# A change to a kernel

A Trainium2 kernel in raw Bass. Each change is traced through the code before it is run; then its result is given, and at the end why.

## The inputs

The reference program's inputs, by name, type and shape:

~~~text
x: float32 [4, 256, 256]
ctx_512: float32 [4, 64, 64]
g_xattn: float32 [4]
g_ffn: float32 [4]
L0_xattn_Wq: float32 [2048, 256]
L0_xattn_w_kc_q: float32 [16, 128, 192]
L0_xattn_w_kc_kv: float32 [16, 128, 64]
L0_xattn_W_qr: float32 [16, 192, 64]
L0_xattn_W_kr: float32 [16, 64, 64]
L0_xattn_Wo: float32 [256, 2048]
L0_ffn_gate_w: float32 [16, 256]
L0_ffn_gate_b: float32 [16]
L0_ffn_w1: float32 [16, 176, 256]
L0_ffn_b1: float32 [16, 176]
L0_ffn_w2: float32 [16, 256, 176]
L0_ffn_b2: float32 [16, 256]
L0_ffn_w3: float32 [16, 176, 256]
L0_ffn_b3: float32 [16, 176]
L0_ffn_ws1: float32 [352, 256]
L0_ffn_bs1: float32 [352]
L0_ffn_ws2: float32 [256, 352]
L0_ffn_bs2: float32 [256]
L0_ffn_ws3: float32 [352, 256]
L0_ffn_bs3: float32 [352]
L1_xattn_Wq: float32 [2048, 256]
L1_xattn_w_kc_q: float32 [16, 128, 192]
L1_xattn_w_kc_kv: float32 [16, 128, 64]
L1_xattn_W_qr: float32 [16, 192, 64]
L1_xattn_W_kr: float32 [16, 64, 64]
L1_xattn_Wo: float32 [256, 2048]
L1_ffn_w1: float32 [1024, 256]
L1_ffn_b1: float32 [1024]
L1_ffn_w2: float32 [256, 1024]
L1_ffn_b2: float32 [256]
L2_xattn_Wq: float32 [256, 256]
L2_xattn_Wkv_expand: float32 [512, 64]
L2_xattn_Wout: float32 [256, 256]
L2_ffn_weight: float32 [256, 256]
L2_ffn_bias: float32 [256]
L3_xattn_Wq: float32 [256, 256]
L3_xattn_Wkv_expand: float32 [512, 64]
L3_xattn_Wout: float32 [256, 256]
L3_ffn_gate_w: float32 [256, 8]
L3_ffn_w_gate_up: float32 [8, 256, 1024]
L3_ffn_w_down: float32 [8, 512, 256]
L3_ffn_shared_gate_up: float32 [256, 1024]
L3_ffn_shared_down: float32 [512, 256]
~~~

## The kernel

This version passes the check below. Parts that the changes do not touch are left out, as marked.

~~~python
from contextlib import ExitStack
import numpy as np
import concourse.bass as bass
from concourse import mybir
P = 128
F32 = mybir.dt.float32
F32R = mybir.dt.float32r
BF16 = mybir.dt.bfloat16
I32 = mybir.dt.int32
ALU = mybir.AluOpType
ACT = mybir.ActivationFunctionType
AX = mybir.AxisListType.X
B, S, D = 4, 256, 256
L, DC = 64, 64
T = B * S // P
TB = S // P
KD = D // P
H = 16
NP = H // 2
HALF = B * S // 2
MAGIC = 12582912.0
MASKED = -2.0 ** 127
E3, TOP3, HID3 = 8, 2, 512
# ... lines 24 to 39 left out
PAIR_END = O_WO + 2 * D
# ... lines 41 to 47 left out
F_END = F_WO + 2 * D
VW = 34
class Count:
    def __init__(self, sem):
        self.sem, self.n, self.grow = sem, 0, None
# ... lines 53 to 56 left out
    def wait(self, eng, n=None):
# ... lines 58 to 65 left out
def mm3(pe, out, a, b, first=True, last=True):
    pe.matmul(out, a[0], b[0], start=first, stop=False)
    pe.matmul(out, a[0], b[1], start=False, stop=False)
    return pe.matmul(out, a[1], b[0], start=False, stop=last)
def program(nc, A, out, DR):
    with ExitStack() as top:
        phase = [""]
        def sbuf(ctx, name, shape, dt=F32):
            return ctx.enter_context(nc.sbuf_tensor(phase[0] + name, shape, dt))
        def kept(ctx, name, shape, dt=F32):
            return ctx.enter_context(nc.sbuf_tensor(phase[0] + name, shape, dt, side="right"))
        def split(ctx, name, shape):
            return sbuf(ctx, name + "_hi", shape, F32R), sbuf(ctx, name + "_lo", shape, F32R)
        def psum(ctx, name, shape, dt=F32):
            return ctx.enter_context(nc.psum_tensor(phase[0] + name, shape, dt))
        used = []
        def sem(ctx, name):
            used.append(nc.alloc_semaphore(phase[0] + name))
            return used[-1]
# ... lines 85 to 128 left out
        def norm(ctx, tag, banks, rooted=0, normalised=0):
# ... lines 130 to 135 left out
            def half(j):
                return slice(j // 2 * HALF, j // 2 * HALF + HALF)
# ... lines 138 to 171 left out
        def latent_rope(Y, AT):
            with ExitStack() as ctx:
# ... lines 174 to 199 left out
                FOLDED = TR[:, :, :].rearrange("p a n -> p (a n)")[:, 0:3 * B * L]
# ... lines 201 to 209 left out
                def half(j):
                    return slice(j // 2 * HALF, j // 2 * HALF + HALF)
                SECTIONS = (slice(O_WQ, O_KR), slice(O_KR, O_CK), slice(O_CK, PAIR_END))
                w_in = sem(ctx, "w_in")
# ... lines 214 to 640 left out
                    def _(act):
                        for n in range(B * ROUNDS):
                            b, r = divmod(n, ROUNDS)
                            act.wait_ge(z_ps, n + 1)
                            if b >= 2:
                                act.wait_ge(out_ps, TB * (b - 1))
                            act.activation(Z[0][:, b % 2, 2 * r * D:2 * (r + 1) * D], ZP[:, n % 4, :], ACT.Copy).then_inc(z_hi, 1)
                        early_root(act, measured, rooted)
# ... lines 649 to 711 left out
                    def _(pool):
                        pool.memset(AF[:, :, :, :].rearrange("p a j n -> p (a j n)"), 0.0).then_inc(padded, 1)
                        pool.tensor_tensor(KVF[:, :], KV[0][0:DC, :].bitcast(F32), KV[1][0:DC, :].bitcast(F32), ALU.add).then_inc(kv_whole, 1)
                        for i in range(scattered, TILES0):
                            scatter(pool, i)
                        for t in range(T):
                            pool.wait_ge(taken[t // (T // 2)], 32)
                            pool.tensor_tensor(XN[:, t, :], SUM[:, t, :], XN[:, t, :], ALU.add).then_inc(whole, 1)
# ... lines 720 to 815 left out
        def attend(tag, GS, values, gate, scale, causal, ahead, WT, ASUM):
            with ExitStack() as ctx:
# ... lines 818 to 842 left out
                with nc.Block() as block:
                    if ahead:
                        @block.sync
                        def _(sp):
                            fetch_ahead(sp, ahead, fetched)
# ... lines 848 to 925 left out
                    def _(pool):
                        for t in range(T):
                            pool.wait_ge(ssum, 2 * t + 2)
                            if t >= 2:
                                pool.wait_ge(turned, t - 1)
                            pool.tensor_tensor(wide(PROB[:, t % 2, :]), wide(DIFF[:, t % 2, :]), SM[:, t % 2, 2, :].unsqueeze(2).broadcast_to((P, H, L)), ALU.mult).then_inc(normed, 1)
                    @block.vector
                    def _(dve):
                        def z_low(n):
                            b, r = divmod(n, ROUNDS)
                            at = slice(2 * r * D, 2 * (r + 1) * D)
# ... lines 937 to 957 left out
                        for i in range(T + 2):
# ... lines 959 to 967 left out
                            if 1 <= i <= T:
                                at = (i - 1) % 2
                                dve.wait_ge(at_hi, i)
                                dve.tensor_tensor(AT[1][:, at, :], flat(TR), AT[0][:, at, :].bitcast(F32), ALU.subtract).then_inc(at_lo, 1)
# ... lines 972 to 978 stand in the diff
                KB = split(ctx, "KB", [P, B, 2, 512])
                QT = split(ctx, "QT", [P, 2, B * S])
# ... lines 981 to 1010 left out
                def spread(dst, src):
                    return (dst.rearrange("p (h l) -> p h l", h=8), src.bitcast(F32).unsqueeze(1).broadcast_to((P, 8, L)),
                            MASKH[:, :].unsqueeze(2).broadcast_to((P, 8, L)), ALU.mult)
                def keys_at(b, j):
                    return slice(j * B * L + b * L, j * B * L + (b + 1) * L)
                with nc.Block() as block:
                    if following:
                        @block.sync
                        def _(sp):
                            next_weights["load"](sp)
# ... lines 1021 to 1026 stand in the diff
                        for j in range(2):
                            c = 2 * B * L + j * P
                            last = mm3(pe, TR[:, 0, j * B * L:(j + 1) * B * L].rearrange("p (b l) -> p b l", b=B), (CWS[0][:, c:c + P], CWS[1][:, c:c + P]), latent)
                        last.then_inc(kv_ps, 1)
                        for b in range(B):
                            twice = [part[:, 2 * b * L:2 * (b + 1) * L] for part in CWS]
                            c = 2 * B * L + D
                            last = mm3(pe, VBANK[b // 2][:, (b % 2) * D:(b % 2 + 1) * D], twice, (CWS[0][:, c:c + D], CWS[1][:, c:c + D]))
# ... lines 1035 to 1037 left out
                        for u in range(4):
                            half, j = divmod(u, 2)
                            pe.wait_ge(nrm["ready"], 2 * (half + 1))
# ... lines 1041 to 1111 left out
                    def _(act):
# ... lines 1113 to 1124 left out
                        for u in range(4):
                            half, j = divmod(u, 2)
                            act.wait_ge(q_ps, u + 1)
                            act.activation(QT[0][:, j, half * HALF:(half + 1) * HALF], QBANK[u], ACT.Copy).then_inc(q_hi, 1)
                        for i in range(STEPS):
# ... lines 1130 to 1135 left out
                            if 2 <= i:
# ... lines 1137 to 1140 left out
                                act.activation(CTS[:, t % 2, :], OP[:, 0:D], ACT.Copy).then_inc(ct_out, 1)
# ... lines 1142 to 1147 left out
                    def _(pool):
# ... lines 1149 to 1154 left out
                        if following:
                            pool.wait_ge(fetched, 32)
                            pool.wait_ge(kv_ps, 3)
                            pool.tensor_copy(CWS[0][:, :], CW[:, :]).then_inc(w_split, 1)
                            pool.wait_ge(w_split, 1)
                            pool.tensor_tensor(CWS[1][:, :], CW[:, :], CWS[0][:, :].bitcast(F32), ALU.subtract).then_inc(w_split, 1)
                            pool.wait_ge(q_ps, 4)
# ... lines 1162 to 1167 stand in the diff
                        dve.wait_ge(k_hi, 1)
                        dve.tensor_tensor(KL[:, :], TR[:, 0, :], KH[:, :].bitcast(F32), ALU.subtract).then_inc(k_lo, 1)
# ... lines 1170 to 1175 left out
                        for u in range(4):
                            half, j = divmod(u, 2)
                            at = slice(half * HALF, (half + 1) * HALF)
                            dve.wait_ge(q_hi, u + 1)
                            dve.tensor_tensor(QT[1][:, j, at], QBANK[u], QT[0][:, j, at].bitcast(F32), ALU.subtract).then_inc(q_lo, 1)
                        def shift(t):
# ... lines 1182 to 1186 left out
                            dve.tensor_tensor(wide(E[:, t % 4, :]), wide(scores(t)), SM[:, t % 2, 0, :].unsqueeze(2).broadcast_to((P, H, L)), ALU.subtract).then_inc(shifted, 1)
# ... lines 1188 to 1212 left out
        def ternary(gate, WT, ASUM, ahead, split_ahead):
            NF = 8
            with ExitStack() as ctx:
# ... lines 1216 to 1221 left out
                HF = sbuf(ctx, "HF", [P, 2, HALF])
                HS = split(ctx, "HS", [P, NF, B * S])
                UP = psum(ctx, "UP", [P, 4, 512])
                NB = psum(ctx, "NB", [P, 4, 512])
# ... lines 1226 to 1228 left out
                CW, QO, CWS, WQ, VB = split_ahead
# ... lines 1230 to 1233 left out
                up_done, gelu_done, h_hi, h_lo = (sem(ctx, s) for s in ("up_done", "gelu_done", "h_hi", "h_lo"))
                down_done, added, stats = sem(ctx, "down_done"), sem(ctx, "added"), sem(ctx, "stats")
                measured, rooted = sem(ctx, "measured"), sem(ctx, "first_roots")
                CHUNKS = [(half, f) for half in range(2) for f in range(NF)]
# ... lines 1238 to 1240 left out
                with nc.Block() as block:
                    @block.sync
                    def _(sp):
                        sp.dma_start(B1[:, :], A["f1_b1"]).then_inc(b_in, 16)
                        sp.dma_start(B2[:, :], A["f1_b2"]).then_inc(b_in, 16)
                        fetch_ahead(sp, ahead, fetched)
# ... lines 1247 to 1326 left out
                    def _(pe):
# ... lines 1328 to 1331 left out
                        def up(n):
                            half, f = CHUNKS[n]
# ... lines 1334 to 1343 left out
                            last.then_inc(up_done, 1)
                        def down(t):
# ... lines 1346 to 1355 left out
                            last.then_inc(down_done, 1)
                        for n in range(FIRST):
                            up(n)
                        for t in range(T):
                            down(t)
                            for n in range(FIRST + 2 * t, min(FIRST + 2 * t + 2, 2 * NF)):
                                up(n)
                        keep_busy(pe, UP[:, 0, :], 14)
        def rounded(dve, count, dst, tmp, src, inv):
            count.inc(dve.tensor_scalar(tmp, src, inv, MAGIC, ALU.mult, ALU.add))
            count.wait(dve)
# ... lines 1367 to 1372 stand in the diff
            WQ = sbuf(ctx, "WQ8", [P, KD, D], BF16)
            WM = sbuf(ctx, "WM", [P, 4, KD])
            WMH = sbuf(ctx, "WMH", [P, KD], F32R)
            WML = sbuf(ctx, "WML", [P, KD])
            IDENTR = sbuf(ctx, "IDENTR", [P, P], F32R)
            WSC = split(ctx, "WSC", [P, KD, P])
            BI = sbuf(ctx, "BI", [P, D])
            BIG = sbuf(ctx, "BIG", [P, D])
            loaded, wst = sem(ctx, "int8_loaded"), Count(sem(ctx, "int8_weight_steps"))
            def load(sp):
                sp.dma_start(WF[:, :, :], A["f2_w"].rearrange("(k p) d -> p k d", p=P)).then_inc(loaded, 16)
                sp.dma_start(BI[:, :], A["f2_bias"]).then_inc(loaded, 16)
                sp.wait_ge(loaded, 32)
            def greatest(dve):
                dve.wait_ge(loaded, 32)
# ... lines 1388 to 1408 left out
        def int8(gate, ahead, prepared):
            WQ, IDENTR, WSC, BIG = prepared
            with ExitStack() as ctx:
# ... lines 1412 to 1432 left out
                with nc.Block() as block:
                    @block.sync
                    def _(sp):
                        fetch_ahead(sp, ahead, fetched)
                    @block.gpsimd
                    def _(pool):
                        pool.wait_ge(x_ready, 2)
                        pool.tensor_tensor(X[:, 4:8, :], X[:, 4:8, :], BIG[:, :].unsqueeze(1).broadcast_to((P, 4, D)), ALU.add).then_inc(bias_added, 1)
                        for t in range(T):
                            pool.wait_ge(ysteps, t + 1)
                            if t == 0:
                                pool.wait_ge(bias_first, 1)
                            if t == 4:
                                pool.wait_ge(bias_added, 1)
                            pool.tensor_tensor(X[:, t, :], X[:, t, :], YS[:, t % 4, :], ALU.add).then_inc(added, 1)
                    @block.scalar
                    def _(act):
                        nrm["deviation"](act)
                        act.wait_ge(wt_ps, 1)
                        act.activation(WQT[:, :, :].rearrange("p k o -> p (k o)"), WP[:, :], ACT.Copy).then_inc(wt_ready, 1)
                        for h in range(2):
                            act.wait_ge(xt_ps, h + 1)
                            act.activation(XQT[:, :, h * HALF:(h + 1) * HALF], TP[:, h, :].rearrange("p (k n) -> p k n", k=KD), ACT.Copy).then_inc(xt_sb, 1)
                        early_root(act, measured, rooted)
# ... lines 1457 to 1493 left out
                    def _(pe):
# ... lines 1495 to 1513 left out
                        for t in range(T):
# ... lines 1515 to 1518 left out
                                last = pe.matmul(OP[:, t % 4, 0:D], XQT[:, k, t * P:(t + 1) * P], WQT[:, k, :], start=k == 0, stop=k == KD - 1)
# ... lines 1520 to 1531 stand in the diff
                HF = sbuf(ctx, "HF", [P, HID3])
                HT = sbuf(ctx, "HT", [P, 2, HID3])
                XB = sbuf(ctx, "XB", [P, NB, ROW])
                XTB = sbuf(ctx, "XTB", [P, 2, D])
# ... lines 1536 to 1545 left out
                CMP = sbuf(ctx, "CMP", [P, 2, T * E * E])
# ... lines 1547 to 1556 left out
                EI = sbuf(ctx, "EI", [P, NT], I32)
                GU = psum(ctx, "GU", [P, 2, 512])
                DN = psum(ctx, "DN", [P, 2, 512])
                HP = psum(ctx, "HP", [P, 512])
# ... lines 1561 to 1566 stand in the diff
                steps = Count(sem(ctx, "norm_steps"))
                logits_ps, r_shift, r_exp = sem(ctx, "logits_in_psum"), sem(ctx, "router_shifted"), sem(ctx, "router_exp")
                route = Count(sem(ctx, "router_steps"))
                tri_ready, chosen, counted = sem(ctx, "tri_ready"), sem(ctx, "chosen"), sem(ctx, "counted")
                slots_ready, weights_ready, experts_ready = sem(ctx, "slots_ready"), sem(ctx, "weights_ready"), sem(ctx, "experts_ready")
                ids_set, copied = sem(ctx, "ids_set"), sem(ctx, "rows_copied")
                scattered, rows_in = sem(ctx, "scattered"), [sem(ctx, f"rows_in_{j}") for j in range(NB)]
                up_done, silu_done, h_full, h_turned, h_out = (sem(ctx, s) for s in ("up_done", "silu_done", "h_full", "h_turned", "h_out"))
                x_turned, x_out, down_done = sem(ctx, "x_turned"), sem(ctx, "x_out"), sem(ctx, "down_done")
                shared_added, y_ready = sem(ctx, "shared_added"), sem(ctx, "y_ready")
                stored, summed = sem(ctx, "stored"), sem(ctx, "summed")
                NBANK = (GU[:, 0, :], GU[:, 1, :], DN[:, 0, :], DN[:, 1, :])
                ITEMS = T + NT
# ... lines 1580 to 1585 stand in the diff
                    @block.sync
                    def _(sp):
                        sp.dma_start(RW[:, :, :], A["f3_router"]).then_inc(small_in, 16)
                        sp.dma_start(BEFORE[:, :], A["before8"]).then_inc(small_in, 16)
# ... lines 1590 to 1599 stand in the diff
                            sp.dma_start(XB[:, i % NB, :], DR["rows3"][i * P:(i + 1) * P, :]).then_inc(rows_in[i % NB], 16)
                            if i == NB - 1:
                                sp.wait_ge(shared_added, T)
# ... lines 1603 to 1605 left out
                    def _(pool):
                        pool.memset(ONEB[:, :], 1.0).then_inc(tri_ready, 1)
                        pool.memset(CHOSEN[:, :, :].rearrange("p t e -> p (t e)"), 0.0).then_inc(tri_ready, 1)
                        pool.wait_ge(ids_in, 16)
# ... lines 1610 to 1615 stand in the diff
                        pool.wait_ge(slots_ready, 1)
                        for k in range(2):
                            for t in range(T):
                                pool.indirect_dma_start(DR["rows3"][:, :], bass.IndirectOffsetOnAxis(ap=SLOT[:, k, t:t + 1], axis=0),
                                                        XE[:, k, t, :], None).then_inc(scattered, 16)
                        pool.wait_ge(stored, 16)
                        for i in range(NT):
# ... lines 1623 to 1625 left out
                            pool.indirect_dma_start(out[:, :], bass.IndirectOffsetOnAxis(ap=XB[:, i % NB, D:D + 1].bitcast(I32), axis=0),
                                                    YB[:, i % 3, :], None, bounds_check=B * S - 1, oob_is_err=False, compute_op=ALU.add).then_inc(summed, 16)
                        pool.wait_ge(summed, 16 * NT)
# ... lines 1629 to 1654 stand in the diff
                            tiles = slice(T // 2 * h, T // 2 * (h + 1))
                            if h == 1:
# ... lines 1657 to 1659 left out
                            for t in range(T // 2 * h, T // 2 * (h + 1)):
                                dve.tensor_scalar(XE[:, 0, t, 0:D], X[:, t, :], MOM[:, t, 0:1], RSTD[:, t:t + 1],
                                                  ALU.subtract, ALU.mult).then_inc(xn_ready, 1)
                        for j in (1, 3):
                            dve.wait_ge(xt_turned, j + 1)
                            dve.tensor_copy(XTF[:, 1, half(j)], NBANK[j]).then_inc(xt_b, 1)
# ... lines 1666 to 1672 left out
                        dve.tensor_tensor(PR[:, 0, :, :], LOG, row(0), ALU.subtract).then_inc(r_shift, 1)
# ... lines 1674 to 1685 left out
                        def rank():
                            eq2 = CMP[:, 1, :].rearrange("p (t n) -> p t n", t=T)
                            did(dve.tensor_tensor(eq2, eq2, BEFORE[:, :].unsqueeze(1).broadcast_to((P, T, E * E)), ALU.mult))
                            did(dve.tensor_tensor(CMP[:, 0, :], CMP[:, 0, :], CMP[:, 1, :], ALU.add))
                            did(dve.tensor_reduce(PR[:, 1, :, :].rearrange("p t e -> p (t e)"), CMP[:, 0, :].rearrange("p (n j) -> p n j", j=E), AX, ALU.add))
                            dve.wait_ge(tri_ready, 3)
                            dve.tensor_scalar(CHOSEN[:, 0:T, :], PR[:, 1, :, :], float(TOP3), None, ALU.is_lt).then_inc(chosen, 1)
                        def weigh():
                            did(dve.scalar_tensor_tensor(out=PR[:, 3, :, :], in0=PR[:, 1, :, :], scalar=float(TOP3), in1=PR[:, 2, :, :], op0=ALU.is_lt, op1=ALU.mult))
                            did(dve.tensor_reduce(SM[:, 3, :], PR[:, 3, :, :], AX, ALU.add))
                            did(dve.reciprocal(SM[:, 4, :], SM[:, 3, :]))
                            did(dve.tensor_tensor(PR[:, 3, :, :], PR[:, 3, :, :], row(4), ALU.mult))
                            did(dve.tensor_scalar(PR[:, 3, :, :], PR[:, 3, :, :], GATE[:, gate:gate + 1], None, ALU.mult))
                            for k in range(2):
                                route.inc(dve.scalar_tensor_tensor(out=WEIGHTS[:, k, :, :], in0=PR[:, 1, :, :], scalar=float(k), in1=PR[:, 3, :, :], op0=ALU.is_equal, op1=ALU.mult))
                            route.wait(dve)
                            dve.tensor_reduce(XE[:, :, :, D + 1:D + 2].rearrange("p k t o -> p k (t o)"), WEIGHTS[:, :, :, :], AX, ALU.add).then_inc(weights_ready, 1)
                        def place():
# ... lines 1704 to 1706 left out
                            did(dve.tensor_scalar(TE[:, 2, :], TE[:, 1, :], MAGIC, None, ALU.subtract))
# ... lines 1708 to 1715 left out
                        def owners():
                            did(dve.tensor_tensor(TE[:, 3, :], TE[:, 0, :], TE[:, 2, :], ALU.add))
# ... lines 1718 to 1727 stand in the diff
                            if n >= T + 2:
                                dve.wait_ge(up_done, n - 1)
                            dve.tensor_copy(XTB[:, n % 2, :], XP[:, 0:D]).then_inc(x_out, 1)
                        def finish(n):
                            dve.wait_ge(down_done, n + 1)
                            src = DN[:, n % 2, 0:D]
                            if n < T:
                                dve.scalar_tensor_tensor(out=X[:, n, :], in0=src, scalar=GATE[:, gate:gate + 1], in1=X[:, n, :], op0=ALU.mult, op1=ALU.add).then_inc(shared_added, 1)
                            else:
                                i = n - T
# ... lines 1738 to 1752 stand in the diff
                        for j in range(4):
                            pe.wait_ge(xn_ready, T // 2 * (j // 2 + 1))
                            for q in range(T // 2):
                                t = j // 2 * (T // 2) + q
                                last = pe.transpose(NBANK[j][:, q * P:(q + 1) * P], XE[:, 0, t, (j % 2) * P:(j % 2 + 1) * P], IDENT[:, :])
                            last.then_inc(xt_turned, 1)
                        pe.wait_ge(small_in, 16 * SMALL)
                        for t in range(T):
                            if t % (T // 2) == 0:
                                pe.wait_ge(xt_a, t // (T // 2) + 1)
                                pe.wait_ge(xt_b, t // (T // 2) + 1)
                            for k in range(KD):
                                last = pe.matmul(LG[:, t * E:(t + 1) * E], XTF[:, k, t * P:(t + 1) * P], RW[:, k, :], start=k == 0, stop=k == KD - 1)
# ... lines 1766 to 1773 stand in the diff
                            pe.matmul(PF[:, 0:(T + 1) * E], TRI[:, :], CHOSEN[:, :, :].rearrange("p t e -> p (t e)"), start=True, stop=False, skip_group_check=True)
# ... lines 1775 to 1828 stand in the diff
        def routed_many(gate, STAGE, MARKED, YB, IDX, stage_in):
            E, NT, NB, NY, HID, ROW = E0, TILES0, 12, 23, HID0, ROW0
            IN_STAGE = 55
            EARLY, EVERY = 3, 8
            ORDER = [("shared", t) for t in range(EARLY)]
# ... lines 1834 to 1837 left out
            ITEMS = len(ORDER)
            AT_TILE = [n for n, (kind, _) in enumerate(ORDER) if kind == "tile"]
            WS = STAGE[:, 0:SHARED0]
            XTF = STAGE[:, F_END:F_END + KD * B * S].rearrange("p (k n) -> p k n", k=KD)
            OHA = MARKED[:, :].bitcast(BF16).rearrange("p (t q e) -> p t q e", t=5, e=E)
            XB = MARKED[:, 0:NB * ROW].rearrange("p (i n) -> p i n", i=NB)
            def result(i):
                place = i % NY
# ... lines 1846 to 1855 left out
            with ExitStack() as ctx:
                W = sbuf(ctx, "W", [P, E, WIDTH0])
# ... lines 1858 to 1861 left out
                XTB = sbuf(ctx, "XTB", [P, 2, D])
                GB = sbuf(ctx, "GB", [P, 2, 2 * HID])
                HG = sbuf(ctx, "HG", [P, 2, 2 * HID])
                HF = sbuf(ctx, "HF", [P, 2, HID + 1])
                HFS = sbuf(ctx, "HFS", [P, 2, 2 * HID + 1])
                HT = sbuf(ctx, "HT", [P, 2, 3 * P])
# ... lines 1868 to 1883 left out
                CW = sbuf(ctx, "WEIGHT", [P, T, E])
# ... lines 1885 to 1915 left out
                up_done, biased, silu_done, h_full, h_turned, h_out = (sem(ctx, s) for s in ("up_done", "biased", "silu_done", "h_full", "h_turned", "h_out"))
                x_turned, x_out, down_done = sem(ctx, "x_turned"), sem(ctx, "x_out"), sem(ctx, "down_done")
                shared_added, y_ready = sem(ctx, "shared_added"), sem(ctx, "y_ready")
# ... lines 1919 to 1925 left out
                def half(j):
                    return slice(j // 2 * HALF, j // 2 * HALF + HALF)
# ... lines 1928 to 2010 left out
                        def silu(n):
                            kind, i = ORDER[n]
                            if kind == "shared":
                                act.wait_ge(up_done, n + 1)
                            else:
                                act.wait_ge(biased, i + 1)
                            if n >= 2:
                                act.wait_ge(h_full, n - 1)
                            src = GU[:, 0, 0:2 * HID] if kind == "shared" else GB[:, n % 2, 0:HID]
                            act.activation(HG[:, n % 2, 0:hidden(n)], src, ACT.Silu).then_inc(silu_done, 1)
# ... lines 2021 to 2160 left out
                        def x_copy(i):
                            dve.wait_ge(x_turned, i + 1)
                            if i >= 2:
                                dve.wait_ge(up_done, AT_TILE[i - 2] + 1)
                            dve.tensor_copy(XTB[:, i % 2, :], XP[:, 0:D]).then_inc(x_out, 1)
                        def finish(n, t):
                            dve.wait_ge(down_done, n + 1)
                            dve.scalar_tensor_tensor(out=X[:, t, :], in0=DN[:, n % 2, 0:D], scalar=GATE[:, gate:gate + 1], in1=X[:, t, :], op0=ALU.mult, op1=ALU.add).then_inc(shared_added, 1)
# ... lines 2169 to 2210 left out
                        def count():
                            keep_busy(pe, RL[:, :], 7)
                            pe.wait_ge(chosen, 1)
                            pe.matmul(RA[:, 0:(T + 1) * E], TRI[:, :], CHOSEN[:, :, :].rearrange("p t e -> p (t e)"), start=True, stop=False, skip_group_check=True)
                            for t in range(T):
                                last = pe.matmul(PLACE[:, t + 1:T + 1, :], ONEB[:, :], CHOSEN[:, t, :].unsqueeze(1).broadcast_to((P, T - t, E)), start=False, stop=t == T - 1, skip_group_check=True)
                            last.then_inc(counted, 1)
# ... lines 2218 to 2253 left out
                        def turn_x(i):
                            pe.wait_ge(rows_in[i % NB], 16 * (i // NB + 1))
                            if i > 0:
                                pe.wait_ge(x_out, i)
                            for k in range(KD):
                                last = pe.transpose(XP[:, k * P:(k + 1) * P], XB[:, i % NB, k * P:(k + 1) * P], IDENT[:, :])
                            last.then_inc(x_turned, 1)
# ... lines 2261 to 2318 left out
        with ExitStack() as ctx:
            phase[0] = "attn0_"
            turned_input(ctx)
            Y = split(ctx, "Y", [P, NP * D])
            AT = split(ctx, "AT", [P, NP * B * S])
# ... lines 2324 to 2327 left out
        phase[0] = "ffn0_"
# ... lines 2329 to 2334 stand in the diff
            stage_in = sem(top, "stage_in")
            phase[0] = "ffn0_"
            pending = routed_many(4, STAGE, MARKED, YB, IDX, stage_in)
            leftover = results.pop_all()
        with ExitStack() as mid:
            CW = sbuf(mid, "CW", [DC, 2 * B * L + 2 * D])
            QO = sbuf(mid, "QO", [P, 4, D])
            HM = sbuf(mid, "HEADMASK", [P, 8])
            ASUM = sbuf(mid, "ASUM", [P, 4])
            with ExitStack() as layer1:
# ... lines 2345 to 2347 left out
                with ExitStack() as ctx:
# ... lines 2349 to 2354 left out
                    def latent_values(b, pair):
                        at = slice(pair * D, (pair + 1) * D)
                        return (KVB[0][:, b, :], KVB[1][:, b, :]), (Y[0][:, at], Y[1][:, at])
                    phase[0] = "attn1_"
                    attend("a1", GS, latent_values, 1, 1.0, False, [(WT, A["f1_w"])], WT, ASUM)
                phase[0] = "kept23_"
                CWS = kept(mid, "CWS_hi", [DC, 2 * B * L + 2 * D], F32R), kept(mid, "CWS_lo", [DC, 2 * B * L + 2 * D], F32R)
                WQ = kept(mid, "WQ_hi", [P, 2, D], F32R), kept(mid, "WQ_lo", [P, 2, D], F32R)
                VB = kept(mid, "VB", [P, B, NP, VW])
                phase[0] = "ffn1_"
                ternary(5, WT, ASUM, [(CW[:, :], A["a2_cw"]), (HM[:, :], A["headmask"]), (QO[:, :, :], A["a2_qo"])], (CW, QO, CWS, WQ, VB))
            clear_semaphores()
            phase[0] = "layer23_"
# ... lines 2368 to 2381 stand in the diff
    return np.repeat(np.sin(f), 2, axis=-1).astype(np.float32), np.repeat(np.cos(f), 2, axis=-1).astype(np.float32)
def mixed_rows(a):
    a = a[list(CHANNELS)].reshape(3, 2, 1, 32, -1)
    return np.repeat(a, 2, 2).reshape(3, P, -1).transpose(1, 0, 2)
def constants():
    sin, cos = rope_table(L, DC)
    sin = np.concatenate([-sin[:, :DC // 2], sin[:, DC // 2:]], axis=1)
    qsin, qcos = rope_table(S, CQ)
# ... lines 2390 to 2435 left out
def expert_weights(a):
    def up(g, u):
        return np.concatenate([g.T.reshape(KD, P, -1), u.T.reshape(KD, P, -1)], 2).transpose(1, 0, 2).reshape(P, -1)
# ... lines 2439 to 2492 left out
~~~

## The check

Each version is built for the chip and then run in the instruction-level simulator with its race detector on. The run must end, and the outputs must be finite and agree with the reference within bounds. A version can fail by a data race, a semaphore race, a deadlock, NaN or inf, wrong values, a read of memory that it has not written, or a refusal by the build. The simulator fills memory that was never written with NaN and refuses most reads of bytes that still belong to an earlier tile.

## Change 1, to the kernel above

~~~diff
--- before.py
+++ after.py
@@ -972,7 +972,7 @@
                             if i < T:
                                 z_low(2 * i + 1)
                         add(T - 1)
-        def plain_attend(tag, gate, CW, QO, MASKH, CWS, WQ, VB, following=None, next_weights=None, normalised=0):
+        def plain_attend(tag, gate, CW, QO, MASKH, CWS, WQ, VB, following=None, next_weights=None, normalised=0, next_shared=None):
             with ExitStack() as ctx:
                 KH = sbuf(ctx, "KH", [P, 2 * B * L], F32R)
                 KL = sbuf(ctx, "KL", [P, 2 * B * L], F32R)
@@ -1021,6 +1021,10 @@
                             sp.dma_start(CW[:, :], A[following + "_cw"]).then_inc(fetched, 16)
                             sp.dma_start(QO[:, 0:2, :], A[following + "_qo"][:, 0:2, :]).then_inc(fetched, 16)
                             sp.wait_ge(fetched, 32)
+                    else:
+                        @block.sync
+                        def _(sp):
+                            next_shared["load"](sp)
                     @block.tensor
                     def _(pe):
                         latent = [part[:, 0:2 * B * L].rearrange("p (b a l) -> p b a l", b=B, a=2)[:, :, 0, :] for part in CWS]
@@ -1162,6 +1166,8 @@
                             pool.tensor_copy(WQ[0][:, :, :], QO[:, 0:2, :]).then_inc(w_split, 1)
                             pool.wait_ge(w_split, 3)
                             pool.tensor_tensor(WQ[1][:, :, :], QO[:, 0:2, :], WQ[0][:, :, :].bitcast(F32), ALU.subtract).then_inc(w_split, 1)
+                        if next_shared:
+                            next_shared["halve"](pool)
                     @block.vector
                     def _(dve):
                         nrm["vector"](dve)
@@ -1367,6 +1373,18 @@
             count.inc(dve.tensor_scalar(tmp, tmp, MAGIC, 127.0, ALU.subtract, ALU.min))
             count.wait(dve)
             return dve.tensor_scalar(dst, tmp, -128.0, None, ALU.max)
+        def shared_weights(ctx, PARTS):
+            RAW = sbuf(ctx, "RAW", [P, KD * 2 * HID3])
+            loaded, halves = sem(ctx, "shared_loaded"), sem(ctx, "shared_halves")
+            def load(sp):
+                sp.dma_start(RAW[:, :], A["f3_w"][E3][:, 0:KD * 2 * HID3]).then_inc(loaded, 16)
+                sp.wait_ge(loaded, 16)
+            def halve(pool):
+                pool.wait_ge(loaded, 16)
+                pool.tensor_copy(PARTS[0], RAW[:, :]).then_inc(halves, 1)
+                pool.wait_ge(halves, 1)
+                pool.tensor_tensor(PARTS[1], RAW[:, :], PARTS[0].bitcast(F32), ALU.subtract).then_inc(halves, 1)
+            return dict(load=load, halve=halve)
         def int8_weights(ctx, gate):
             WF = sbuf(ctx, "WF", [P, KD, D])
             WR = sbuf(ctx, "WR", [P, KD, D])
@@ -1520,12 +1538,14 @@
                             last.then_inc(out_ps, 1)
                         pe.wait_ge(scaled_steps, 1)
                         keep_busy(pe, SP[:, :], 20)
-        def routed(gate):
+        def routed(gate, WS):
             E, NT, NB, ROW = E3, TILES3, 6, ROW3
             UPW = KD * 2 * HID3
             WIDTH = UPW + HID3 // P * D
             with ExitStack() as ctx:
-                W = sbuf(ctx, "W", [P, E + 1, WIDTH])
+                W = sbuf(ctx, "W", [P, E, WIDTH])
+                WD = sbuf(ctx, "WD", [P, WIDTH - UPW])
+                XT = split(ctx, "XT", [P, KD, B * S])
                 XE = sbuf(ctx, "XE", [P, 2, T, ROW])
                 XTF = XN[:, :, :].rearrange("p t d -> p (t d)").rearrange("p (k n) -> p k n", k=KD)
                 HG = sbuf(ctx, "HG", [P, HID3])
@@ -1561,6 +1581,7 @@
                 XP = psum(ctx, "XP", [P, 512])
                 LG = psum(ctx, "LG", [P, 512])
                 PF = psum(ctx, "PF", [P, 512])
+                xt_hi, xt_lo = sem(ctx, "xt_hi"), sem(ctx, "xt_lo")
                 small_in, ids_in = sem(ctx, "small_in"), sem(ctx, "ids_in")
                 w_in, shared_in = sem(ctx, "w_in"), sem(ctx, "shared_in")
                 std_ready, xn_ready, xt_turned, xt_a, xt_b = (sem(ctx, s) for s in ("std_ready", "xn_ready", "xt_turned", "xt_by_act", "xt_by_dve"))
@@ -1580,6 +1601,9 @@
                 LOG = LG[:, 0:T * E].rearrange("p (t e) -> p t e", t=T)
                 PLACE = PF[:, 0:(T + 1) * E].rearrange("p (t e) -> p t e", t=T + 1)
                 SMALL = 4
+                LATER = XB[:, :, :].rearrange("p i n -> p (i n)")
+                HIDDEN = [LATER[:, c * HALF:(c + 1) * HALF] for c in range(3)] + [HF[:, :], CMP[:, 0, :], CMP[:, 1, :], HT[:, 0, :], HT[:, 1, :]]
+                PAIRS = ((GU[:, 0, :], GU[:, 1, :]), (HP[:, :], XP[:, :]))
                 def half(j):
                     return slice(j // 2 * HALF, j // 2 * HALF + HALF)
                 with nc.Block() as block:
@@ -1590,10 +1614,11 @@
                         sp.dma_start(TRIF[:, :], A["earlier"]).then_inc(small_in, 16)
                         sp.dma_start(COUNTUP[:, :], A["count_up"]).then_inc(small_in, 16)
                         sp.dma_start(IDS[:, :], A["token_ids"]).then_inc(ids_in, 16)
-                        sp.dma_start(W[:, E, :], A["f3_w"][E]).then_inc(shared_in, 16)
+                        sp.dma_start(WD[:, :], A["f3_w"][E][:, UPW:WIDTH]).then_inc(shared_in, 16)
                         for e in range(E):
                             sp.dma_start(W[:, e, :], A["f3_w"][e]).then_inc(w_in, 16)
                         sp.wait_ge(scattered, 16 * 2 * T)
+                        sp.wait_ge(down_done, T // 2)
                         for i in range(NT):
                             if i >= NB:
                                 sp.wait_ge(summed, 16 * (i - NB + 1))
@@ -1610,6 +1635,10 @@
                         for k in range(2):
                             pool.tensor_copy(XE[:, k, :, D:D + 1].bitcast(I32), IDS[:, :].unsqueeze(2)).then_inc(ids_set, 1)
                         pool.wait_ge(ids_set, 2)
+                        for j in range(4):
+                            pool.wait_ge(xt_b if j % 2 else xt_a, j // 2 + 1)
+                            pool.wait_ge(xt_hi, j + 1)
+                            pool.tensor_tensor(XT[1][:, j % 2, half(j)], XTF[:, j % 2, half(j)], XT[0][:, j % 2, half(j)].bitcast(F32), ALU.subtract).then_inc(xt_lo, 1)
                         pool.wait_ge(xn_ready, T)
                         pool.wait_ge(copied, 1)
                         pool.wait_ge(weights_ready, 1)
@@ -1629,26 +1658,32 @@
                     @block.scalar
                     def _(act):
                         act.activation(STD[:, T // 2:T], MOM[:, T // 2:T, 1], ACT.Sqrt, bias=EPS[:, 0:1]).then_inc(std_ready, 1)
-                        for j in (0, 2):
+                        for j in range(4):
                             act.wait_ge(xt_turned, j + 1)
-                            act.activation(XTF[:, 0, half(j)], NBANK[j], ACT.Copy).then_inc(xt_a, 1)
+                            if j % 2 == 0:
+                                act.activation(XTF[:, 0, half(j)], NBANK[j], ACT.Copy).then_inc(xt_a, 1)
+                            act.activation(XT[0][:, j % 2, half(j)], NBANK[j], ACT.Copy).then_inc(xt_hi, 1)
                         act.wait_ge(r_shift, 1)
                         act.activation(PR[:, 1, :, :], PR[:, 0, :, :], ACT.Exp).then_inc(r_exp, 1)
                         def silu(n):
                             act.wait_ge(up_done, n + 1)
                             if n > 0:
                                 act.wait_ge(h_full, n)
-                            act.activation(HG[:, :], GU[:, 0, :], ACT.Silu).then_inc(silu_done, 1)
+                            act.activation(HG[:, :], PAIRS[n % 2][0] if n < T else GU[:, 0, :], ACT.Silu).then_inc(silu_done, 1)
                         def h_copy(n):
-                            act.wait_ge(h_turned, n + 1)
-                            if n >= 2:
+                            act.wait_ge(h_turned, n - T + 1)
+                            if n < T + 2:
+                                act.wait_ge(down_done, T)
+                            else:
                                 act.wait_ge(down_done, n - 1)
                             act.activation(HT[:, n % 2, :], HP[:, :], ACT.Copy).then_inc(h_out, 1)
-                        for n in range(ITEMS):
+                        for s in range(T):
+                            silu(s)
+                            if s == 0:
+                                act.activation(XE[:, 1, :, 0:D], XE[:, 0, :, 0:D], ACT.Copy).then_inc(copied, 1)
+                        for n in range(T, ITEMS):
                             silu(n)
                             h_copy(n)
-                            if n == 0:
-                                act.activation(XE[:, 1, :, 0:D], XE[:, 0, :, 0:D], ACT.Copy).then_inc(copied, 1)
                     @block.vector
                     def _(dve):
                         for h in range(2):
@@ -1718,10 +1753,13 @@
                             did(dve.tensor_tensor(PAST[:, :, :], COUNTUP[:, :].unsqueeze(2).broadcast_to((P, NT, E)), TE[:, 3, :].unsqueeze(1).broadcast_to((P, NT, E)), ALU.is_ge))
                             did(dve.tensor_reduce(EIF[:, :], PAST[:, :, :], AX, ALU.add))
                             dve.tensor_scalar(EI[:, :], EIF[:, :], float(E - 1), None, ALU.min).then_inc(experts_ready, 1)
+                        def shared_full(s):
+                            dve.wait_ge(silu_done, s + 1)
+                            dve.tensor_tensor(HIDDEN[s], PAIRS[s % 2][1], HG[:, :], ALU.mult).then_inc(h_full, 1)
                         def full(n):
                             dve.wait_ge(silu_done, n + 1)
-                            if n > 0:
-                                dve.wait_ge(h_turned, n)
+                            if n > T:
+                                dve.wait_ge(h_turned, n - T)
                             dve.tensor_tensor(HF[:, :], GU[:, 1, :], HG[:, :], ALU.mult).then_inc(h_full, 1)
                         def x_copy(n):
                             dve.wait_ge(x_turned, n - T + 1)
@@ -1738,15 +1776,26 @@
                                 if i >= 3:
                                     dve.wait_ge(summed, 16 * (i - 2))
                                 dve.tensor_scalar(YB[:, i % 3, :], src, XB[:, i % NB, D + 1:D + 2], None, ALU.mult).then_inc(y_ready, 1)
-                        BETWEEN = {0: rank, 1: weigh, 2: place, 3: owners}
-                        for n in range(ITEMS):
-                            if n + 1 >= T and n + 1 < ITEMS:
+                        rank()
+                        shared_full(0)
+                        weigh()
+                        shared_full(1)
+                        place()
+                        shared_full(2)
+                        shared_full(3)
+                        owners()
+                        for s in range(4, T):
+                            shared_full(s)
+                            finish(s - 4)
+                        for n in range(4, T):
+                            finish(n)
+                        x_copy(T)
+                        for n in range(T, ITEMS):
+                            if n + 1 < ITEMS:
                                 x_copy(n + 1)
                             full(n)
-                            if n > 0:
+                            if n > T:
                                 finish(n - 1)
-                            if n in BETWEEN:
-                                BETWEEN[n]()
                         finish(ITEMS - 1)
                     @block.tensor
                     def _(pe):
@@ -1766,8 +1815,6 @@
                         last.then_inc(logits_ps, 1)
                         flat = W[:, :, :].rearrange("p e n -> p (e n)")
                         def weights(e, at, n):
-                            if isinstance(e, int):
-                                return W[:, e, at:at + n]
                             return flat[:, bass.ds(e * WIDTH + at, n)]
                         def count():
                             pe.wait_ge(chosen, 1)
@@ -1775,54 +1822,81 @@
                             for t in range(T):
                                 last = pe.matmul(PLACE[:, t + 1:T + 1, :], ONEB[:, :], CHOSEN[:, t, :].unsqueeze(1).broadcast_to((P, T - t, E)), start=False, stop=t == T - 1, skip_group_check=True)
                             last.then_inc(counted, 1)
-                        def up(n, e):
-                            if n > 0:
-                                pe.wait_ge(h_full, n)
-                            if n >= T:
-                                pe.wait_ge(x_out, n - T + 1)
+                        def shared_up(s):
+                            h, c = divmod(s, 4)
+                            pe.wait_ge(xt_hi, 2 * h + 2)
+                            pe.wait_ge(xt_lo, 2 * h + 2)
+                            if s >= 2:
+                                pe.wait_ge(h_full, s - 1)
                             for m in range(2):
                                 for k in range(KD):
-                                    x = XTF[:, k, n * P:(n + 1) * P] if n < T else XTB[:, n % 2, k * P:(k + 1) * P]
-                                    last = pe.matmul(GU[:, m, :], x, weights(e, k * 2 * HID3 + m * HID3, HID3), start=k == 0, stop=k == KD - 1)
+                                    at = slice(k * 2 * HID3 + m * HID3 + c * P, k * 2 * HID3 + m * HID3 + (c + 1) * P)
+                                    last = mm3(pe, PAIRS[s % 2][m], (WS[0][:, at], WS[1][:, at]),
+                                               [x[:, k, h * HALF:(h + 1) * HALF] for x in XT], first=k == 0, last=k == KD - 1)
+                            last.then_inc(up_done, 1)
+                        def shared_down(t):
+                            h, q = divmod(t, T // 2)
+                            pe.wait_ge(h_full, 4 * h + 4)
+                            if t >= 2:
+                                pe.wait_ge(shared_added, t - 1)
+                            for c in range(HID3 // P):
+                                last = pe.matmul(DN[:, t % 2, 0:D], HIDDEN[4 * h + c][:, q * P:(q + 1) * P], WD[:, c * D:(c + 1) * D], start=c == 0, stop=c == HID3 // P - 1)
+                            last.then_inc(down_done, 1)
+                        def up(n, e):
+                            pe.wait_ge(h_full, n)
+                            pe.wait_ge(x_out, n - T + 1)
+                            for m in range(2):
+                                for k in range(KD):
+                                    last = pe.matmul(GU[:, m, :], XTB[:, n % 2, k * P:(k + 1) * P], weights(e, k * 2 * HID3 + m * HID3, HID3), start=k == 0, stop=k == KD - 1)
                             last.then_inc(up_done, 1)
                         def turn_x(n):
                             i = n - T
                             pe.wait_ge(rows_in[i % NB], 16 * (i // NB + 1))
                             if i > 0:
                                 pe.wait_ge(x_out, i)
+                            else:
+                                pe.wait_ge(h_full, T)
                             for k in range(KD):
                                 last = pe.transpose(XP[:, k * P:(k + 1) * P], XB[:, i % NB, k * P:(k + 1) * P], IDENT[:, :])
                             last.then_inc(x_turned, 1)
                         def turn_h(n):
                             pe.wait_ge(h_full, n + 1)
-                            if n > 0:
-                                pe.wait_ge(h_out, n)
+                            if n > T:
+                                pe.wait_ge(h_out, n - T)
                             for c in range(HID3 // P):
                                 last = pe.transpose(HP[:, c * P:(c + 1) * P], HF[:, c * P:(c + 1) * P], IDENT[:, :])
                             last.then_inc(h_turned, 1)
                         def down(n, e):
-                            pe.wait_ge(h_out, n + 1)
-                            if 2 <= n < T + 2:
+                            pe.wait_ge(h_out, n - T + 1)
+                            if n < T + 2:
                                 pe.wait_ge(shared_added, n - 1)
-                            elif n >= 2:
+                            else:
                                 pe.wait_ge(y_ready, n - T - 1)
                             for c in range(HID3 // P):
                                 last = pe.matmul(DN[:, n % 2, 0:D], HT[:, n % 2, c * P:(c + 1) * P], weights(e, UPW + c * D, D), start=c == 0, stop=c == HID3 // P - 1)
                             last.then_inc(down_done, 1)
+                        shared_up(0)
+                        shared_up(1)
+                        count()
+                        shared_up(2)
+                        shared_up(3)
                         pe.wait_ge(shared_in, 16)
+                        for s in range(4, T):
+                            shared_up(s)
+                            shared_down(s - 4)
+                        for t in range(4, T):
+                            shared_down(t)
+                        pe.wait_ge(experts_ready, 1)
+                        turn_x(T)
+                        pe.wait_ge(w_in, 16 * E)
                         before = None
-                        for n in range(ITEMS):
-                            if n == T:
-                                pe.wait_ge(w_in, 16 * E)
-                                pe.wait_ge(experts_ready, 1)
-                            e = E if n < T else pe.value_load(EI[0:1, n - T:n - T + 1], min_val=0, max_val=E - 1)
+                        for n in range(T, ITEMS):
+                            e = pe.value_load(EI[0:1, n - T:n - T + 1], min_val=0, max_val=E - 1)
                             up(n, e)
-                            if n + 1 >= T and n + 1 < ITEMS:
+                            if n + 1 < ITEMS:
                                 turn_x(n + 1)
-                            if n > 0:
+                            if n > T:
                                 down(n - 1, before)
-                            if n == 1:
-                                count()
                             turn_h(n)
                             before = e
                         down(ITEMS - 1, before)
@@ -2329,6 +2403,7 @@
         with ExitStack() as results:
             phase[0] = "kept_"
             STAGE = kept(top, "STAGE", [P, 2 * F_END])
+            STAGE_AT = nc.sbuf_top
             MARKED = kept(results, "MARKED", [P, 5 * E0 * P // 2])
             YB = kept(results, "YB", [P, 8, D])
             IDX = kept(results, "IDX", [P, TILES0], I32)
@@ -2368,14 +2443,16 @@
             turned_input(mid)
             phase[0] = "ffn2_"
             prepared, next_weights = int8_weights(mid, 6)
+            SHARED = [nc.alloc_sbuf_tensor_at(f"shared_up_{i}", [P, KD * 2 * HID3], F32R, offset=STAGE_AT + i * KD * 2 * HID3 * 4)[:, :] for i in range(2)]
+            next_shared = shared_weights(mid, SHARED)
             for layer in (2, 3):
                 phase[0] = f"attn{layer}_"
-                plain_attend(f"a{layer}", layer, CW, QO, HM, CWS, WQ, VB, "a3" if layer == 2 else None, next_weights if layer == 2 else None, normalised=int(layer == 2))
+                plain_attend(f"a{layer}", layer, CW, QO, HM, CWS, WQ, VB, "a3" if layer == 2 else None, next_weights if layer == 2 else None, normalised=int(layer == 2), next_shared=next_shared if layer == 3 else None)
                 if layer == 2:
                     phase[0] = "ffn2_"
                     int8(6, [(QO[:, 2:4, :], A["a3_qo"][:, 2:4, :])], prepared)
         phase[0] = "ffn3_"
-        routed(7)
+        routed(7, SHARED)
 def rope_table(length, dim):
     inv = (np.float32(1.0) / np.power(np.float32(10000.0), np.arange(0, dim, 2, dtype=np.float32) / np.float32(dim))).astype(np.float32)
     f = np.arange(length, dtype=np.float32)[:, None] * inv[None, :]
~~~

### Trace

1. The hunks, in order.
- `plain_attend` gains `next_shared`. Layer 3 gains a sync block that runs `load`, and Pool runs `halve`.
- `shared_weights` is new: `RAW` of 8192 bytes, semaphores `shared_loaded` and `shared_halves`, outputs `PARTS`.
- `routed` takes `WS`. `W` drops a slot; `WD` and the pair `XT` are added, with `xt_hi`, `xt_lo`, `LATER`, `HIDDEN` and `PAIRS`.
- Sync loads `WD` and gates the `XB` loads on `down_done`. Pool writes `XT[1]`. ACT writes `XT[0]`, `silu` reads from `PAIRS` for n < T, and `h_copy` is renumbered.
- DVE gains `shared_full` and a new order. PE gains `shared_up`, `shared_down` and a new order.
- `STAGE_AT` and `SHARED` alias `STAGE`.

2. Weights. `RAW` is filled by one DMA on `loaded`, and Pool waits for 16. It writes `PARTS[0]`, waits `halves >= 1`, then writes `PARTS[1]` from `RAW` and `PARTS[0]`. All operands are in SBUF, so Pool is legal. Only layer 3 receives a non-None `next_shared`, and only layer 3 takes the `else`. The PE reads come in a later Block, after Pool's stream of layer 3 ends. Both halves are written under the `SHARED` names before that.

3. Does the alias fit in `STAGE`? The two halves take 2*2048*4 = 16384 bytes. `routed_many` slices `STAGE[:, F_END:F_END + KD * B * S]`, 2048 columns inside `2 * F_END`, so `F_END >= 2048` and `STAGE` has at least 16384 bytes. `STAGE` belongs to `top`, so no other tile takes that room. The value of `nc.sbuf_top` after a right-side allocation is not printed; the code uses it as the lower edge of `STAGE`.

4. Space in `routed`. `W` goes from 110592 to 98304 bytes; `WD` adds 4096 and `XT` 16384, a growth of 8192. `RAW` belongs to `mid`, gone by then. The whole sum cannot be formed because `F_END` is left out.

5. Sizes of `HIDDEN`. `XE` uses columns up to D+1, so `ROW >= 258`, and `XB` has at least 6*258 = 1548 columns against 3*512 = 1536. `HF`, `CMP[:, 0, :]` (8*64) and each `HT` slot have 512. There are eight distinct places for s = 0..7.

6. Values. `shared_up(s)` uses the weights as stationary operand, K=128 by M=128, with 512 moving columns, giving hidden by token. Column `k*1024 + m*512 + c*128` matches the gate and up layout. With `first=k == 0` each bank holds one group. `shared_down(t)` takes `HIDDEN[4h+c][:, q*P:...]` against `WD[:, c*D:...]`, giving token by D. The tile is 4h+q = t, as `finish(t)` expects.

7. `XT`. Pool at j=1 waits `xt_b >= 1` and `xt_hi >= 2`; at j=3, 2 and 4. ACT's `xt_a` is 1 after j=0 and 2 after j=2. PE waits for both counts at 2, then 4. `shared_up(0)` overwrites GU, which was `NBANK[0]` and `NBANK[1]`: ACT's reads are covered by `xt_hi >= 2`, and DVE's read by Pool's wait on `xt_b` behind `xt_lo`. The DN banks are first rewritten after counts of 4.

8. Do ACT and DVE now read one bank together? ACT runs `activation(XT[0][:, j % 2, half(j)], NBANK[j], ...)` for j = 1 and 3 after `xt_turned >= j + 1`. DVE runs `tensor_copy(XTF[:, 1, half(j)], NBANK[j])` after the same count. Nothing orders the two. The PSUM page of the Trainium skill counts read against read on one bank and quadrant as a collision on silicon. Both accesses are reads, so no byte is written concurrently. Whether the simulator's detector flags reads alone cannot be settled from the printed lines. This stays open.

9. The pairs. `shared_up(2)` waits `h_full >= 1` and `shared_up(7)` waits 6: the user two trips back has been read by both ACT and DVE. `silu(n)` waits `h_full >= n`, which protects `HG`. ACT reads GU0 or HP while DVE reads GU1 or XP, different banks.

10. Progress. DVE: `rank`, `shared_full(0)`, `weigh`, `shared_full(1)`, `place`. PE: up 0, up 1, `count`, which needs `chosen` from `rank`. `shared_full(0)` needs silu 0, up 0 and `xt_lo >= 2`; Pool supplies these before its `copied` and `weights_ready` waits. `shared_down(2)` needs `shared_added >= 1`: `finish(0)` follows `shared_full(4)` and needs only down 0. `shared_down(3)` needs `finish(1)`, after `shared_full(5)`. After up 7, downs 4..7 need `h_full >= 8` and run against finishes 3..7. No cycle.

11. Reuse of the hidden places. `XB` is loaded after `down_done >= 4`, when downs 0..3 have read `HIDDEN[0..2]`. `full(8)` rewrites `HF` after `finish(3)` saw four downs. `h_copy(8)` and `h_copy(9)` wait `down_done >= 8`, past the last read of HT. `CMP` is overwritten by `shared_full(4)` after `rank`; its last printed reads are waited by `did`.

12. Hand-over to experts. `turn_x(8)` writes XP after `h_full >= 8`. `turn_h(8)` writes HP after `h_full >= 9`. `up(8)` waits `h_full >= 8` and `x_out >= 1`. `down(8)` waits `shared_added >= 7`, clearing DN0 after tile 6; `down(9)` waits 8; `down(10)` waits `y_ready >= 1`. `h_copy(10)` waits `down_done >= 9`, so down 8 has read `HT[:, 0, :]`. At the last item `h_turned`, `h_out` and `x_out` all count from T consistently.

13. Could DVE stall on `x_copy(9)` before `full(8)`? PE issues `up(8)`, then `turn_x(9)`, which waits `x_out >= 1` from `x_copy(8)`. Both are available, so it proceeds. Sync at i = 5 waits `shared_added >= 8`, reached before any expert finish.

14. Weighing. No deadlock, wrong index or uninitialised read appears. The riskiest new access by bytes is the `XB` reuse, closed by `sp.wait_ge(down_done, T // 2)`. The residual risk is the unordered read pair on `NBANK[1]` and `NBANK[3]`, then the unprinted space total. The forecast is a pass, with a bank conflict as the leading alternative.

Verdict before the run: it passes the check (chance of passing: 64 in 100).

### Result

The version failed with a data race.

~~~text
PsumBankConflict: PSUM bank conflict (core 0): Activation READ(ffn3_GU) and the earlier DVE READ(ffn3_GU) both use PSUM bank 1, partitions 0-31, and nothing orders them: the earlier instruction is DVE instruction #949 and engine Activation is only synchronized with DVE instructions through #943.
Prior Instruction I-13323 : DVE TensorCopy wait:S[ffn3_xt_turned]>=2 out=[dt.float32@XN_set+1024:[[2048, 128], [1, 512]]] in=[dt.float32@ffn3_GU_set+512:[[1024, 128], [1, 512]]]  update:S[ffn3_xt_by_dve]++1
Current Instruction I-13137 : ACT Activation wait:S[ffn3_xt_turned]>=2 out=[dt.float32r@ffn3_XT_hi_set+1024:[[2048, 128], [1, 512]]] in=[dt.float32@ffn3_GU_set+512:[[1024, 128], [1, 512]], 0, 1, 0] func=ActivationFunctionType.Copy  update:S[ffn3_xt_hi]++1
~~~

## Trying a fix

Step 8 left this open: Activation's copy of `NBANK[1]` into `XT[0]` and DVE's copy into `XTF` both wait only for `xt_turned` at 2, so DVE #949 is unordered. `NBANK[3]` has the same slip. ACT's odd reads need DVE's `xt_b` count.

~~~diff
--- before.py
+++ after.py
@@ -1663,4 +1663,6 @@
                             if j % 2 == 0:
                                 act.activation(XTF[:, 0, half(j)], NBANK[j], ACT.Copy).then_inc(xt_a, 1)
+                            else:
+                                act.wait_ge(xt_b, j // 2 + 1)
                             act.activation(XT[0][:, j % 2, half(j)], NBANK[j], ACT.Copy).then_inc(xt_hi, 1)
                         act.wait_ge(r_shift, 1)
~~~

ACT now reads `NBANK[1]` after `xt_b` reaches 1 and `NBANK[3]` after it reaches 2, so DVE's reads come first. DVE's two copies wait only for `xt_turned`, which needs nothing behind ACT's new waits, so no cycle arises. No count or space total changes. The remaining risk is a later fault that this conflict hid, in the bank pairs, the reused `XB` places or the alias of `STAGE`; the printed waits appear to cover them. Chance of passing: 84 in 100.

The patched version passed the check.

The pass confirms that ordering ACT's odd reads behind DVE's removes the conflict and that no other fault stops the version in the simulator; the patched version was not run on a chip. The patch cures the fault and keeps the whole change. It gives up the overlap of the two engines' copies of one bank. The wait for `NBANK[3]` rests on the code, since no run tested it alone.

## Why change 1 failed

The rule that decides the case is in the Trainium skill's page "PSUM — Partial Sum Buffer": two engines may not access one bank and quadrant at once, reads against reads included. In the kernel before the change ACT copied j = 0 and 2 and DVE copied 1 and 3, so each bank had one reader.

On a chip. The harm comes whenever the reads overlap, which equal waits allow: by that page, ScalarE read with VectorE read raises `PSUM_COLLISION`, and colliding readers mostly get wrong data. Not run on a chip.

The trace in hindsight. Step 8 found the exact pair and cited the skill's rule, then weakened it with "Both accesses are reads, so no byte is written concurrently". The rule concerns access to the bank, so that remark has no bearing. The forecast of a pass then assumed that the checker ignores read pairs, and nothing printed supports that. The printed code was enough to find the missing order: ACT waits on `xt_b` nowhere in the failing loop. Step 14 named the pair as a residual risk and still forecast a pass.

Step 10's finding of no cycle holds for the patched version too. The added waits need only DVE's copies, and those come before `rank()` in DVE's stream and wait for nothing that ACT does after its new waits.

To carry over. When a change gives a PSUM bank a second reading engine, compare the two readers' waits with each other as well as with the writer: on trn2 a ScalarE read and a VectorE read of one bank and quadrant need an order between them.
